# A change to a kernel

A Trainium2 kernel in raw Bass. Each change is traced through the code before it is run; then its result is given, and at the end why.

## The inputs

From the reference program:

~~~python
kernel_name = 'mk_audio_tower_d1_tok_audfeat256_c0a4a2'
~~~

The reference program's inputs, by name, type and shape:

~~~text
x: float32 [128, 1000, 16]
L0_tok_W: float32 [256, 256]
L0_tok_b: float32 [256]
L0_tok_gamma: float32 [256]
L0_tok_beta: float32 [256]
L0_attn_Wq: float32 [256, 256]
L0_attn_bq: float32 [256]
L0_attn_Wk: float32 [256, 256]
L0_attn_bk: float32 [256]
L0_attn_Wv: float32 [256, 256]
L0_attn_bv: float32 [256]
L0_attn_scale: float32 [1]
L0_ffn_router_w1: float32 [256, 128]
L0_ffn_router_b1: float32 [128]
L0_ffn_router_w2: float32 [128, 6]
L0_ffn_router_b2: float32 [6]
L0_ffn_expert_w1: float32 [6, 256, 256]
L0_ffn_expert_b1: float32 [6, 256]
L0_ffn_expert_w2: float32 [6, 256, 256]
L0_ffn_expert_b2: float32 [6, 256]
L0_ffn_expert_w3: float32 [6, 256, 256]
L0_ffn_expert_b3: float32 [6, 256]
~~~

## The kernel

This version passes the check below. Parts that the changes do not touch are left out, as marked.

~~~python
from collections import namedtuple
from contextlib import ExitStack
import numpy as np
import concourse.bass as bass
from concourse import mybir
F32 = mybir.dt.float32
F32R = mybir.dt.float32r
BF16 = mybir.dt.bfloat16
I32 = mybir.dt.int32
U32 = mybir.dt.uint32
ALU = mybir.AluOpType
ACT = mybir.ActivationFunctionType
AX_X = mybir.AxisListType.X
P = 128
BATCH, SEQ, FEAT = 128, 1000, 16
PATCH, STRIDE = 16, 8
TOK = (SEQ - PATCH) // STRIDE + 1
ROWS_X = SEQ * FEAT // P
D = 256
DC = D // P
NE, TOPK = 6, 2
E8 = 8
EPS = 1e-5
GB = 4
G = BATCH // GB
GT = GB * TOK
NTOK = BATCH * TOK
DEPTH = 5
RING = 3
SENT = 4
KEPT = 4
# ... lines 32 to 41 left out
EARLY = 6
DECIDE = 19
NCHUNK = NE * 3 * DC
FIRST_CHUNKS = 4
assert 3 * FIRST_CHUNKS + G - 2 * FIRST_CHUNKS == NCHUNK
SMALL = 2 * DC + D + E8
LN1_N, AV_N, TOPK_N, POS_N = 15, 14, 23, 4
ADDED = 16 * TB
HALF_ADDED = 16 * HB
SPARE = -(-(NH + 2 * NT - NTOK * TOPK // HALF) * HALF // TILE)
YO = 4
TAILS = 8
ROW, EXPERT, NEW_W, NEW_SMALL, ADD_AT, COLS = range(6)
# ... lines 55 to 60 left out
DRAIN = G + 1
# ... lines 62 to 72 left out
def wait(eng, sem, value):
    if value <= 0:
        return
    eng.wait_ge(sem, value)
def wait_apart(eng, sem, value, passed):
    eng.wait_ge(sem, value)
    eng.sem_inc(passed, 1)
def audio_tower(nc, x, tok_w, tok_b, tok_gamma, tok_beta, wq, bq, wk, bk, wv, bv, scale,
                rw1, rb1, rw2, rb2, eweights, esmall, out):
    with ExitStack() as ctx:
        def sb(name, shape, dt=F32):
            return ctx.enter_context(nc.sbuf_tensor(name, shape, dt))
        def sem(name):
            return ctx.enter_context(nc.semaphore(name))
        banks = [ctx.enter_context(nc.psum_tensor(f"bank{i}", [P, 512], F32)) for i in range(8)]
        rows_dram = nc.dram_tensor("expert_rows", [NE * REGION + SPARE * TILE, REC], F32, kind="Internal").ap()
        split_dram = nc.dram_tensor("split_weights", [NCHUNK, P, 2 * D], F32, kind="Internal").ap()
        tab_dram = nc.dram_tensor("tile_table", [NT, COLS], I32, kind="Internal").ap()
        half_dram = nc.dram_tensor("half_table", [NH, HCOLS], I32, kind="Internal").ap()
        ident = sb("ident", [P, P])
# ... lines 93 to 99 stand in the diff
        gamma_bc, beta_bc = sb("gamma_bc", [P, D]), sb("beta_bc", [P, D])
        bq_col, bk_col, score_col = (sb(n, [P, DC]) for n in ("bq_col", "bk_col", "score_col"))
        key_sum, shift_col, key_bias, rest_col = (sb(n, [P, DC]) for n in ("key_sum", "shift_col", "key_bias", "rest_col"))
# ... lines 103 to 109 left out
        h = sb("h", [P, KEPT, GB, D])
        rec = sb("rec", [P, SENT, GB, REC])
        stats = sb("stats", [P, 3, GB, 6])
        mv = sb("mv", [P, 3, GB, 2])
        square = sb("square", [P, D])
        tok_mean, bias_mean = sb("tok_mean", [P, DC]), sb("bias_mean", [P, 1])
        vareps = sb("vareps", [P, 3, GB])
        rstd = sb("rstd", [P, 3, GB])
        nmr = sb("nmr", [P, 2, GB])
# ... lines 119 to 165 left out
        with ExitStack() as part_a:
            def sba(name, shape, dt=F32):
# ... lines 168 to 174 stand in the diff
            y = sba("y", [P, GB, D])
            xn1 = sba("xn1", [P, GB, D])
            xn1T_hi, xn1T_lo = sba("xn1T_hi", [P, DC, GT], F32R), sba("xn1T_lo", [P, DC, GT], F32R)
            xn1T = sba("xn1T", [P, 2, DC, GT])
            qT = sba("qT", [P, DC, GT])
            v_sb = sba("v_sb", [P, GB, D])
            probs = sba("probs", [P, GB, TOK + 1])
            pT = sba("pT", [P, GB * TOK])
            xn2T = sba("xn2T", [P, DC, GT])
            rhT = sba("rhT", [P, GT])
# ... lines 185 to 190 left out
        yo = sb("yo", [P, YO, TB, D])
        gsel = sb("gsel", [P, TB, E8])
# ... lines 193 to 199 stand in the diff
            "txT_ps", "tx_act", "tx_lo", "h1_ps", "h1_v", "h1_split", "h2_ps", "h2_v", "h2_split",
            "tail_kept", "y_ps", "y_dve", "y_gated", "dve_passed", "pool_passed", "sp_passed",
# ... lines 202 to 204 left out
        h2_stored = [sem(f"h2_stored{i}") for i in range(KEPT)]
        scattered = [sem(f"scattered{i}") for i in range(SENT)]
        raw_loaded = [sem(f"raw_loaded{i}") for i in range(RING)]
        w_stored = [sem(f"w_stored{i}") for i in range(RING)]
        rows_loaded = [sem(f"rows_loaded{i}") for i in range(SLOTS)]
# ... lines 210 to 216 stand in the diff
                return ()
            if it < FIRST_CHUNKS:
# ... lines 219 to 221 left out
        def deviations(it):
            return 2 * (it + 2)
        def uses(slot, ring):
            return (G - slot + ring - 1) // ring
        def pipeline(step):
            def straight(it):
                def group_of(s):
                    g = it - s
                    return (g, g % RING, g // RING) if 0 <= g < G else None
# ... lines 231 to 235 left out
        def bank_read(eng, *uses):
            for s, g, count in uses:
                if 0 <= g < G:
                    eng.wait_ge(s, count)
                    return
# ... lines 241 to 282 left out
        def _(sp):
            def const(dst, src):
                sp.dma_start(dst, src).then_inc(S["const_loaded"], 16)
            def load_x(g):
                wait(sp, S["xT_low"], g - RING + 1)
                sp.dma_start(x_in[:, g % RING, :], x[:, bass.ds(g * (GB * ROWS_X), GB * ROWS_X)]
                             ).then_inc(x_loaded[g % RING], 16)
            def load_chunk(n):
                wait(sp, S["w_low"], n - RING + 1)
                sp.dma_start(raw_w[:, n % RING, :], eweights[bass.ds(n, 1), :, :].rearrange("o p n -> (o p) n")
# ... lines 293 to 301 stand in the diff
            const(rw2_sb[:], rw2)
            const(rb2_bc[:], rb2.to_broadcast([P, NE]))
# ... lines 304 to 306 left out
            def spare_rows(i):
                if i < 2:
                    sp.dma_start(out[NTOK + i * TILE:NTOK + (i + 1) * TILE, :].rearrange("(p j) n -> p j n", p=P),
                                 pad_rows[:, :, 0:D]).then_inc(S["dummy_cleared"], 16)
                else:
                    at = NE * REGION + (i - 2) * TILE
                    src = pad_rows[:] if i % 2 == 0 else xg[:, 0, :, :]
                    sp.dma_start(rows_dram[at:at + TILE, :].rearrange("(p j) n -> p (j n)", p=P),
                                 src.rearrange("p j n -> p (j n)")).then_inc(S["dummy_cleared"], 16)
            load_x(1)
            def step(it, group_of):
# ... lines 318 to 326 left out
                for n in chunks_of(it):
                    sp.wait_ge(S["w_high"], n + 1)
                    sp.wait_ge(S["w_low"], n + 1)
# ... lines 330 to 334 left out
                if group_of(2):
                    g, slot, rnd = group_of(2)
                    sp.wait_ge(S["av"], g * AV_N + 1 + GB)
# ... lines 338 to 344 stand in the diff
                    early_rows(it - (DRAIN - 7))
                if DRAIN - 5 <= it < DRAIN - 5 + WSLOTS:
# ... lines 347 to 480 left out
                sp.wait_ge(y_added[i], (NT - i + 1) // 2 * ADDED)
            sp.wait_ge(S["half_added"], NH * HALF_ADDED)
# ... lines 483 to 496 stand in the diff
                               pattern=[[-1, P]], channel_multiplier=1).then_inc(done, 1)
            pool.iota(iota8[:], [[1, E8]], base=0, channel_multiplier=0,
                      allow_small_or_imprecise_dtypes=True).then_inc(done, 1)
            pool.iota(tokid[:], [[TOK, GB]], base=0, channel_multiplier=1,
                      allow_small_or_imprecise_dtypes=True).then_inc(done, 1)
            pool.iota(place[:, RING - 1, GB, :], [[REGION, E8]], base=0, channel_multiplier=0,
                      allow_small_or_imprecise_dtypes=True).then_inc(done, 1)
            pool.iota(t_iota[:], [[-1, SLOTS + 1]], base=-EARLY, channel_multiplier=1,
                      allow_small_or_imprecise_dtypes=True).then_inc(done, 1)
            pool.iota(t_base[:], [[REGION, E8]], base=0, channel_multiplier=0,
                      allow_small_or_imprecise_dtypes=True).then_inc(done, 1)
            pool.iota(t_pair[:], [[0, 1]], base=-1, channel_multiplier=1).then_inc(done, 1)
            pool.memset(t_zero[:], 0.0).then_inc(done, 1)
# ... lines 510 to 516 stand in the diff
                      channel_multiplier=TB).then_inc(done, 1)
            pool.memset(picked[:], 0.0).then_inc(done, 1)
            def inverse_std(norms, ready, n):
                count = len(range(NORMS)[norms])
                pool.tensor_scalar(vareps[0:TOK, norms, :], mv[0:TOK, norms, :, 1], EPS, None, ALU.add).then_inc(ready, 1)
                pool.wait_ge(ready, n * 2 + 1)
                pool.tensor_tensor(rstd[0:TOK, norms, :], vareps[0:TOK, norms, :],
                                   neghalf[0:TOK, :].unsqueeze(1).to_broadcast([TOK, count, GB]), ALU.pow
# ... lines 525 to 531 left out
                        rec[0:TOK, slot, j, :], None).then_inc(scattered[slot], 16)
            def step(it, group_of):
                xa, x0, x2, x4, x5 = (group_of(s) for s in (-1, 0, 2, 4, 5))
                if x0:
                    g, slot, rnd = x0
                    wait(pool, S["xn1_ready"], g * GB)
                    wait_apart(pool, S["ln1"], g * LN1_N + 2 + 3 * GB, S["pool_passed"])
                    inverse_std(slice(1, 2), S["rstd2"], g)
                if x5:
                    scatter(x5[0], range(5, 8))
                if xa:
                    g, slot, rnd = xa
                    wait_apart(pool, S["squares"], (g + 1) * GB, S["pool_passed"])
                if x2:
                    g, slot, rnd = x2
                    wait(pool, S["xn2_ready"], g * GB)
                    wait_apart(pool, S["av"], g * AV_N + 1 + 3 * GB, S["pool_passed"])
                if xa or x2:
                    inverse_std(slice(0, NORMS, 2) if xa and x2 else slice(0, 1) if xa else slice(2, NORMS),
                                S["rstd13"], it + 1)
                if x4:
                    g, slot, rnd = x4
                    pool.wait_ge(S["pos"], (g + 1) * POS_N)
# ... lines 555 to 578 left out
            def add_half(t):
# ... lines 580 to 582 left out
                wait_apart(pool, y_added[0], even, S["pool_passed"])
                wait_apart(pool, y_added[1], odd, S["pool_passed"])
                add_rows(t, S["half_added"])
            def add_rows(t, landing):
                wait_apart(pool, S["y_gated"], gated_up_to(t.q + 1), S["pool_passed"])
# ... lines 588 to 591 left out
            for t in ORDER:
                if t.half:
                    add_half(t)
                else:
# ... lines 596 to 602 stand in the diff
                return mm
            one = ones_r[:].bitcast(F32)
            def fold_weights():
                pe.wait_ge(S["const_loaded"], N_CONST)
# ... lines 607 to 618 left out
                for c in range(DC):
                    mm = pe.matmul(banks[2][0:1, 0:D], one[:, 0:1], proj_raw["v"][:, c, :],
                                   start=(c == 0), stop=(c == DC - 1))
                mm.then_inc(S["fold_ps"], 1)
            def fold_rest():
# ... lines 624 to 628 left out
                for c in range(DC):
                    mm = pe.matmul(banks[3][:, DC:DC + 1], one, rest_col[:, c:c + 1], start=(c == 0), stop=(c == DC - 1))
                mm.then_inc(S["fold_ps"], 1)
            def step(it, group_of):
                xa, x1, x2, x3, x4 = (group_of(s) for s in (-1, 1, 2, 3, 4))
                if it == 1:
                    pe.wait_ge(S["bv_ready"], 1)
                if x1:
                    g, slot, rnd = x1
                    for c in range(DC):
                        bank_read(pe, (S["av"], it - 3, (it - 3) * AV_N + 3 + 2 * c), (S["q_sb"], it - 2, (it - 2) * 2 + 2))
                        for j in range(GB):
                            pe.wait_ge(S["xn1_ready"], g * GB + j + 1)
                            mm = pe.transpose(banks[1 + c][:, j * TOK:(j + 1) * TOK],
                                              xn1[0:TOK, j, c * P:(c + 1) * P], ident[0:TOK, 0:TOK])
                        mm.then_inc(S["xn1T_ps"], 1)
                if x2:
                    g, slot, rnd = x2
                    pe.wait_ge(S["q_sb"], g * 2 + 2)
                    bank_read(pe, (S["rh_sb"], it - 4, it - 3), (S["probs_ready"], it - 3, (it - 3) * GB + GB))
                    for j in range(GB):
                        for c in range(DC):
                            mm = pe.matmul(banks[5][0:TOK, j * TOK:(j + 1) * TOK], qT[:, c, j * TOK:(j + 1) * TOK],
# ... lines 652 to 658 stand in the diff
                if it == DRAIN:
                    second_layer(ORDER[0], 6, S["h1_v"], 1)
                if it == DRAIN + 1:
                    first_layer(ORDER[1], 6)
                if it == DRAIN + 2:
                    second_layer(ORDER[1], 4, S["rh_sb"], G - 1)
                if it == 0:
                    fold_weights()
                if xa:
                    g, slot, rnd = xa
                    pe.wait_ge(S["xT_high"], g + 1)
                    pe.wait_ge(S["xT_low"], g + 1)
# ... lines 671 to 686 stand in the diff
                if x3:
                    g, slot, rnd = x3
                    for c in range(DC):
                        if c == 0:
                            bank_read(pe, (S["v_ready"], it - 2, (it - 2) * 2 + 2), (S["pos"], it - 5, (it - 5) * POS_N + 1))
                        else:
                            bank_read(pe, (S["v_ready"], it - 2, (it - 2) * 2 + 1), (S["pT_sb"], it - 3, it - 2))
                        for j in range(GB):
                            pe.wait_ge(S["xn2_ready"], g * GB + j + 1)
                            mm = pe.transpose(banks[3 + c][:, j * TOK:(j + 1) * TOK],
# ... lines 697 to 703 stand in the diff
                    pe.wait_ge(S["xn1T_low"], g * 2 + 2)
                    bank_read(pe, (S["topk"], it - 4, (it - 4) * TOPK_N + 1), (S["q_sb"], it - 2, (it - 2) * 2 + 1))
                    for m in range(DC):
                        for c in range(DC):
                            mm = product(banks[m][:, 0:GT], [proj["q"][:, b, c, m * P:(m + 1) * P] for b in range(2)],
                                         [xn1T_hi[:, c, :], xn1T_lo[:, c, :]], c == 0, c == DC - 1)
                        mm.then_inc(S["q_ps"], 1)
                if x4:
                    g, slot, rnd = x4
                    pe.wait_ge(S["topk"], g * TOPK_N + 17)
                    bank_read(pe, (S["xn2T_sb"], it - 3, (it - 3) * 2 + 1), (S["pos"], it - 5, (it - 5) * POS_N + 1))
                    W = (GB + 1) * E8
                    pe.matmul(banks[3][0:TOK, 0:W], before[0:TOK, 0:TOK], picked[0:TOK, :], start=True, stop=False,
                              skip_group_check=True)
                    for k in range(1, GB + 1):
                        mm = pe.matmul(banks[3][0:TOK, k * E8:W], ones[0:TOK, 0:TOK], picked[0:TOK, 0:W - k * E8],
                                       start=False, stop=(k == GB), skip_group_check=True)
                    mm.then_inc(S["pos_ps"], 1)
                if x2:
                    g, slot, rnd = x2
                    bank_read(pe, (S["xn2T_sb"], it - 3, (it - 3) * 2 + 2), (S["v_ready"], it - 2, (it - 2) * 2 + 1))
                    for j in range(GB):
                        pe.wait_ge(S["probs_ready"], g * GB + j + 1)
                        mm = pe.transpose(banks[4][0:TOK + 1, j * TOK:(j + 1) * TOK], probs[0:TOK, j, :],
                                          ident[0:TOK, 0:TOK])
                    mm.then_inc(S["pT_ps"], 1)
                if x3:
# ... lines 731 to 733 left out
                    for c in range(DC):
                        mm = pe.matmul(banks[5][:, 0:GT], rw1_sb[:, c, :], xn2T[:, c, :],
                                       start=(c == 0), stop=(c == DC - 1))
                    mm.then_inc(S["rh_ps"], 1)
                if x2:
# ... lines 739 to 743 left out
                    for pair in range(2):
                        bank_read(pe, ((S["q_sb"], it - 1, (it - 1) * 2 + 2), (S["xn1T_sb"], it - 1, (it - 1) * 4 + 2))[pair],
                                  (S["av"], it - 3, (it - 3) * AV_N + 3 + 2 * pair))
                        for j in (0, 1):
                            b = 2 * pair + j
                            mm = pe.matmul(banks[1 + pair][0:TOK, j * D:(j + 1) * D], pT[0:TOK + 1, b * TOK:(b + 1) * TOK],
                                           v_sb[0:TOK + 1, b, :], start=True, stop=True)
                        mm.then_inc(S["av_ps"], 1)
                if x3:
# ... lines 753 to 755 left out
                    for j in range(GB):
                        mm = pe.matmul(banks[0][0:TOK, j * E8:j * E8 + NE], rhT[:, j * TOK:(j + 1) * TOK], rw2_sb[:],
# ... lines 758 to 767 left out
                if x1:
# ... lines 769 to 771 left out
                    for pair in range(2):
# ... lines 773 to 777 left out
                        for j in (0, 1):
                            b = 2 * pair + j
                            into = banks[4 - pair][0:TOK, j * D:(j + 1) * D]
                            for c in range(DC):
                                mm = product(into, [t[:, c, b * TOK:(b + 1) * TOK] for t in (xn1T_hi, xn1T_lo)],
                                             [proj["v"][:, b2, c, :] for b2 in range(2)], c == 0, c == DC - 1)
                        mm.then_inc(S["v_ps"], 1)
            def turn(t, at):
                rows_here(pe, t)
                for c in range(DC):
                    if at == 0:
                        pe.wait_ge(S["tx_act"], t.q * 4 - 3 + c)
                    for j in range(t.blocks):
                        mm = pe.transpose(banks[at + c][:, j * P:(j + 1) * P], rows_in(t)[:, j, c * P:(c + 1) * P],
                                          ident[:])
                    mm.then_inc(S["txT_ps"], 1)
            def layer(t, n, bank, hi, lo, read, count, done):
                w, cols = weights_in(t), t.blocks * P
                for m in range(DC):
                    wait(pe, read, count + m)
                    for c in range(DC):
                        for p, (wh, act) in enumerate(((0, hi), (0, lo), (1, hi))):
                            mm = pe.matmul(banks[bank + m][:, 0:cols], w[:, n, c, wh, m * P:(m + 1) * P], act[:, c, 0:cols],
# ... lines 801 to 811 left out
            def third_layer(t):
# ... lines 813 to 815 left out
                for b in range(2):
# ... lines 817 to 820 left out
                    for i in range(each):
                        j = b * each + i
                        for c in range(DC):
                            for p, (act, wh) in enumerate(((h2_hi, 0), (h2_lo, 0), (h2_hi, 1))):
                                mm = pe.matmul(banks[6 + b][:, i * D:(i + 1) * D],
# ... lines 826 to 843 left out
        def _(act):
            def const(dst, src):
                act.dma_start(dst, src).then_inc(S["const_loaded"], 16)
            const(wk_raw[:], wk.rearrange("(c p) n -> p c n", p=P))
            const(proj_raw["v"][:], wv.rearrange("(c p) n -> p c n", p=P))
            for dst, src in ((gamma_bc, tok_gamma), (beta_bc, tok_beta)):
                const(dst[:], src.to_broadcast([P, D]))
            const(bq_col[:], bq)
            const(bk_col[:], bk)
# ... lines 853 to 860 stand in the diff
                    g, slot, rnd = x4
                    act.wait_ge(S["topk"], g * TOPK_N + 3)
# ... lines 863 to 865 left out
                if x1:
                    g, slot, rnd = x1
                    for c in range(DC):
                        act.wait_ge(S["xn1T_ps"], g * 2 + c + 1)
                        wait(act, S["xn1T_low"], g * 2 - 1 + c)
                        act.activation(xn1T[:, g % 2, c, :], banks[1 + c][:, 0:GT], ACT.Identity,
                                       bias=ones_r[:, 0:1].bitcast(F32)).then_inc(S["xn1T_sb"], 1)
# ... lines 873 to 893 left out
                if x3:
                    g, slot, rnd = x3
                    for c in range(DC):
                        act.wait_ge(S["xn2T_ps"], g * 2 + c + 1)
                        act.activation(xn2T[:, c, :], banks[3 + c][:, 0:GT], ACT.Identity).then_inc(S["xn2T_sb"], 1)
                if it == DRAIN:
                    second_values(ORDER[0], 6)
                if x4:
                    g, slot, rnd = x4
                    act.wait_ge(S["topk"], g * TOPK_N + 15)
                    act.activation(gexp[0:TOK, :], gap[0:TOK, :], ACT.Exp).then_inc(S["gate_exp"], 1)
                if xs:
                    g, slot, rnd = xs
                    act.wait_ge(x_loaded[slot], rnd * 16 + 16)
                    wait(act, S["tok_ps"], g * 2)
                    wait(act, S["xT_low"], g)
                    act.activation(xT_hi[:], x_in[:, slot, :], ACT.Identity).then_inc(S["xT_high"], 1)
# ... lines 911 to 927 stand in the diff
                        act.wait_ge(S["folded"], 3)
                    for m in range(DC):
                        act.wait_ge(S["q_ps"], g * 2 + m + 1)
                        act.activation(qT[:, m, :], banks[m][:, 0:GT], ACT.Identity, bias=score_col[:, m:m + 1]
                                       ).then_inc(S["q_sb"], 1)
                if x2:
                    g, slot, rnd = x2
                    act.wait_ge(S["pT_ps"], g + 1)
                    act.activation(pT[0:TOK + 1, :], banks[4][0:TOK + 1, 0:GT], ACT.Identity).then_inc(S["pT_sb"], 1)
# ... lines 937 to 946 left out
                for n in chunks_of(it):
                    act.wait_ge(raw_loaded[n % RING], n // RING * 16 + 16)
# ... lines 949 to 954 stand in the diff
                    act.wait_ge(S["rstd2"], g * 2 + 2)
                    wait(act, S["xn1T_ps"], g * 2)
                    for j in range(GB):
                        act.activation(xn1[0:TOK, j, :], h[0:TOK, g % KEPT, j, :], ACT.Identity,
                                       bias=nmr[0:TOK, 0, j:j + 1], scale=rstd[0:TOK, 1, j:j + 1]
                                       ).then_inc(S["xn1_ready"], 1)
                if it == 0:
                    act.wait_ge(S["const_loaded"], N_CONST)
                    high_halves("v")
                    act.wait_ge(S["fold_sb"], 9)
                    act.activation(proj["q"][:, 0, :, :], qk_raw[:], ACT.Identity).then_inc(S["proj_high"], 1)
                if x1:
                    g, slot, rnd = x1
                    for pair in range(2):
                        act.wait_ge(S["v_ps"], g * 2 + pair + 1)
# ... lines 970 to 975 stand in the diff
                    act.wait_ge(S["txT_ps"], t.q * 2 + c + 1)
                    if c == 0:
                        wait(act, S["tx_lo"], t.q * 2)
                    act.activation(xv[:, c, 0:cols], banks[at + c][:, 0:cols], ACT.Identity).then_inc(S["tx_act"], 1)
                for c in range(DC):
                    act.wait_ge(S["tx_act"], t.q * 4 + 1 + c)
                    act.activation(x_hi[:, c, 0:cols], xv[:, c, 0:cols], ACT.Identity).then_inc(S["tx_act"], 1)
            def first_values(t, bank):
                cols = t.blocks * P
                small_here(act, t)
                for m in range(DC):
                    act.wait_ge(S["h1_ps"], t.q * 2 + m + 1)
                    wait(act, S["h1_split"], t.q * 4 - 2 + 2 * m)
# ... lines 989 to 997 left out
            def gate_rows(t):
                for j in range(t.blocks):
                    act.wait_ge(S["y_dve"], t.q * 4 + 3 + j // (t.blocks // 2))
                    act.activation(sums_out(t)[:, j, :], sums_out(t)[:, j, :], ACT.Identity,
                                   scale=gate_out(t)[:, j:j + 1]).then_inc(S["y_gated"], 1)
# ... lines 1003 to 1013 left out
        def _(v):
            def low_halves(n, high):
# ... lines 1016 to 1025 stand in the diff
                v.tensor_reduce(tok_mean[:], proj_raw["tok"][:], AX_X, ALU.add).then_inc(s, 1)
                v.wait_ge(s, 1)
                v.scalar_tensor_tensor(out=proj_raw["tok"][:], in0=tok_mean[:].unsqueeze(2).to_broadcast([P, DC, D]),
                                       scalar=-1.0 / D, in1=proj_raw["tok"][:], op0=ALU.mult, op1=ALU.add).then_inc(s, 1)
# ... lines 1030 to 1045 stand in the diff
                    v.bn_aggr(mv[R, which, j, :], stats[R, which, j, :]).then_inc(s, 1)
            def fold_weights():
                s = S["fold_sb"]
                v.reciprocal(invs_col[:], scale_col[:]).then_inc(S["invs"], 1)
                v.wait_ge(S["fold_ps"], 1)
                v.tensor_reduce(key_sum[:], banks[0][:].rearrange("p (m n) -> p m n", m=DC), AX_X, ALU.add).then_inc(s, 1)
                v.tensor_tensor(bv_row[:], bias_raw["v"][0:1, :], banks[2][0:1, 0:D], ALU.subtract
                                ).then_inc(S["bv_ready"], 1)
                v.tensor_copy(key_bias[:], banks[1][:, DC:2 * DC]).then_inc(s, 1)
                v.tensor_tensor(rest_col[:], bq_col[:], bk_col[:], ALU.mult).then_inc(s, 1)
                v.wait_ge(s, 1)
                v.tensor_tensor(shift_col[:], banks[1][:, 0:DC], key_sum[:], ALU.subtract).then_inc(s, 1)
# ... lines 1058 to 1075 left out
            def step(it, group_of):
                xs, xa, x0, x1, x2, x3, x4 = (group_of(s) for s in range(-2, DEPTH))
# ... lines 1078 to 1089 left out
                if x1:
                    g, slot, rnd = x1
                    for c in range(DC):
                        v.wait_ge(S["xn1T_sb"], g * 4 + 3 + c)
                        v.tensor_tensor(xn1T_lo[:, c, :], xn1T[:, g % 2, c, :], xn1T_hi[:, c, :].bitcast(F32), ALU.subtract
                                        ).then_inc(S["xn1T_low"], 1)
# ... lines 1096 to 1101 left out
                if x0:
                    g, slot, rnd = x0
                    at = g * LN1_N
# ... lines 1105 to 1122 stand in the diff
                    v.wait_ge(S["pos_ps"], g + 1)
                    wait(v, S["pos"], at)
                    carry = place[R, (slot - 1) % RING, GB, :]
                    v.tensor_tensor(place[R, slot, :, :],
                                    banks[3][R, 0:(GB + 1) * E8].rearrange("p (b e) -> p b e", e=E8),
                                    carry.unsqueeze(1).to_broadcast([TOK, GB + 1, E8]), ALU.add).then_inc(S["pos"], 1)
                if x4 and x4[0] == DECIDE:
                    choose_early(*x4)
                if x4 and x4[0] == G - 1:
                    v.wait_ge(S["pos"], x4[0] * POS_N + 1)
                    v.tensor_copy(pad_at[:], place[0:1, x4[1], GB, :]).then_inc(S["table"], 1)
                if x4:
# ... lines 1135 to 1141 left out
                    v.tensor_reduce(rowf[R, :, :], placed[R, :, :, :], AX_X, ALU.add).then_inc(S["pos"], 1)
                    v.wait_ge(S["pos"], at + 3)
                    wait(v, scattered[g % SENT], g // SENT * (16 * GB * TOPK))
                    v.tensor_copy(row_i[R, g % SENT, :, :], rowf[R, :, :]).then_inc(S["pos"], 1)
                if x2:
                    g, slot, rnd = x2
                    v.wait_ge(S["probs_ready"], g * GB + GB)
                    v.reciprocal(rinv[R, :], probs[R, :, TOK]).then_inc(S["av"], 1)
                if xs:
                    g, slot, rnd = xs
                    v.wait_ge(S["xT_high"], g + 1)
                    v.tensor_tensor(xT_lo[:], x_in[:, slot, :], xT_hi[:].bitcast(F32), ALU.subtract
                                    ).then_inc(S["xT_low"], 1)
# ... lines 1155 to 1168 stand in the diff
                    g, slot, rnd = x2
                    at = g * AV_N
                    v.wait_ge(S["av"], at + 1)
                    for j in range(GB):
                        v.wait_ge(S["av_ps"], g * 2 + j // 2 + 1)
                        v.scalar_tensor_tensor(out=h[R, g % KEPT, j, :],
# ... lines 1175 to 1198 stand in the diff
                    split(ORDER[1], h1v, h1_hi, h1_lo, S["h1_v"], S["h1_split"])
                if x3:
# ... lines 1201 to 1203 left out
            def shifts(g):
                v.wait_ge(S["rstd2"], g * 2 + 2)
                v.scalar_tensor_tensor(out=nmr[R, 0, :], in0=mv[R, 1, :, 0], scalar=-1.0, in1=rstd[R, 1, :],
                                       op0=ALU.mult, op1=ALU.mult).then_inc(S["ln1"], 1)
            def choose_early(g, slot, rnd):
                s = S["early"]
                v.wait_ge(S["pos"], g * POS_N + 1)
                v.tensor_tensor(t_count[R, :], place[R, slot, GB, :], t_base[R, :], ALU.subtract).then_inc(s, 1)
# ... lines 1212 to 1479 left out
~~~

## The check

Each version is built for the chip and then run in the instruction-level simulator with its race detector on. The run must end, and the outputs must be finite and agree with the reference within bounds. A version can fail by a data race, a semaphore race, a deadlock, NaN or inf, wrong values, a read of memory that it has not written, or a refusal by the build. The simulator fills memory that was never written with NaN and refuses most reads of bytes that still belong to an earlier tile.

## Change 1, to the kernel above

~~~diff
--- before.py
+++ after.py
@@ -93,7 +93,7 @@
         before = sb("before", [P, P], BF16)
         ones = sb("ones", [P, P], BF16)
         proj = {n: sb(f"{n}_proj", [P, 2, DC, D], F32R) for n in ("tok", "q", "v")}
-        bias_row = {n: sb(f"{n}_bias", [P, D], F32R) for n in ("tok",)}
+        bias_bc = sb("tok_bias_bc", [P, D])
         ones_r = sb("ones_r", [P, P], F32R)
         rw1_sb = sb("rw1_sb", [P, DC, P])
         rw2_sb = sb("rw2_sb", [P, NE])
@@ -168,7 +168,7 @@
                 return part_a.enter_context(nc.sbuf_tensor(name, shape, dt))
             proj_raw = {n: sba(f"{n}_raw", [P, DC, D]) for n in ("tok", "v")}
             wq_raw, wk_raw, qk_raw = (sba(n, [P, DC, D]) for n in ("wq_raw", "wk_raw", "qk_raw"))
-            bias_raw = {n: sba(f"{n}_bias_raw", [P, D]) for n in ("tok", "v")}
+            bias_raw = {n: sba(f"{n}_bias_raw", [P, D]) for n in ("v",)}
             bv_row = sba("bv_row", [1, D])
             x_in = sba("x_in", [P, RING, GB * ROWS_X])
             xT_hi, xT_lo = sba("xT_hi", [P, GB * ROWS_X], F32R), sba("xT_lo", [P, GB * ROWS_X], F32R)
@@ -193,7 +193,7 @@
         gcol = sb("gcol", [P, YO, TB])
         S = {n: sem(n) for n in (
             "tok_loaded", "tok_bias_loaded", "const_loaded", "centred", "squares", "pool_const", "dve_const", "invs", "proj_high", "proj_low", "bias_zero",
-            "w_high", "w_low", "dummy_cleared", "xT_high", "xT_low", "xn1T_low", "tok_ps", "ln1", "rstd13", "rstd2", "xn1_ready", "xn1T_ps", "xn1T_sb",
+            "w_high", "w_low", "dummy_cleared", "xT_high", "xT_low", "xn1T_low", "tok_ps", "embedded", "ln1", "rstd13", "rstd2", "xn1_ready", "xn1T_ps", "xn1T_sb",
             "fold_ps", "fold_sb", "folded", "bv_ready", "bv_placed", "q_ps", "q_sb", "v_ps", "v_ready", "scores_ps", "score_max", "probs_ready", "pT_ps", "pT_sb",
             "av_ps", "av", "xn2_ready", "xn2T_ps", "xn2T_sb", "rh_ps", "rh_sb", "logits_ps", "topk", "gate_exp",
             "pos_ps", "pos", "early", "table", "pads_written", "tab_kept", "tab_loaded",
@@ -210,7 +210,7 @@
         w_loaded = [[sem(f"w{n + 1}_loaded{i}") for n in range(3)] for i in range(WSLOTS)]
         small_loaded = [sem(f"small_loaded{i}") for i in range(SLOTS)]
         y_added = [sem(f"y_added{i}") for i in range(2)]
-        N_TOK_BIAS = 16 * 2
+        N_TOK_BIAS = 16
         N_CONST = 16 * 13
         def chunks_of(it):
             if it < 0:
@@ -293,9 +293,7 @@
                              ).then_inc(raw_loaded[n % RING], 16)
             load_x(0)
             sp.dma_start(proj_raw["tok"][:], tok_w.rearrange("(c p) n -> p c n", p=P)).then_inc(S["tok_loaded"], 16)
-            sp.wait_ge(S["pool_const"], 1)
-            for r in (0, 32):
-                sp.dma_start(bias_raw["tok"][r:r + 1, :], tok_b).then_inc(S["tok_bias_loaded"], 16)
+            sp.dma_start(bias_bc[:], tok_b.to_broadcast([P, D])).then_inc(S["tok_bias_loaded"], 16)
             const(wq_raw[:], wq.rearrange("(c p) n -> p c n", p=P))
             const(bias_raw["v"][0:1, :], bv)
             const(rw1_sb[:], rw1.rearrange("(c p) n -> p c n", p=P))
@@ -338,7 +336,7 @@
                     sp.dma_start(out[bass.ds(g * GT, GT), :].rearrange("(b p) n -> p b n", p=TOK),
                                  h[0:TOK, g % KEPT, :, :]).then_inc(h2_stored[g % KEPT], 16)
                 if it == DEPTH:
-                    sp.wait_ge(S["pool_const"], 21)
+                    sp.wait_ge(S["pool_const"], 19)
                 if DEPTH <= it < DEPTH + 2 + SPARE:
                     spare_rows(it - DEPTH)
                 if DRAIN - 7 <= it < DRAIN - 5:
@@ -483,14 +481,12 @@
         @block.gpsimd
         def _(pool):
             done = S["pool_const"]
-            pool.memset(bias_raw["tok"][0:33, :], 0.0).then_inc(done, 1)
-            pool.memset(bias_row["tok"][:].bitcast(F32), 0.0).then_inc(done, 1)
             pool.memset(ones_r[:].bitcast(F32), 1.0).then_inc(done, 1)
             pool.memset(neghalf[:], -0.5).then_inc(done, 1)
             pool.memset(ident[:], 0.0).then_inc(done, 1)
             pool.memset(before[:], 0.0).then_inc(done, 1)
             pool.memset(ones[:], 1.0).then_inc(done, 1)
-            pool.wait_ge(done, 7)
+            pool.wait_ge(done, 5)
             pool.affine_select(out=ident[:], in_=ident[:], compare_op=ALU.not_equal, fill=1.0, base=0,
                                pattern=[[-1, P]], channel_multiplier=1).then_inc(done, 1)
             pool.affine_select(out=before[:], in_=before[:], compare_op=ALU.is_ge, fill=1.0, base=0,
@@ -510,7 +506,7 @@
             pool.memset(logits[:], -1e30).then_inc(done, 1)
             pool.memset(pad_rows[:], 0.0).then_inc(done, 1)
             pool.memset(xg[:, 0, :, :], 0.0).then_inc(done, 1)
-            pool.wait_ge(done, 19)
+            pool.wait_ge(done, 17)
             pool.iota(xg[:, 0, :, D + E8:REC].bitcast(I32).rearrange("p j o -> p (j o)"), [[1, TB]], base=NTOK + TILE,
                       channel_multiplier=TB).then_inc(done, 1)
             pool.iota(pad_rows[:, :, D + E8:REC].bitcast(I32).rearrange("p j o -> p (j o)"), [[1, TB]], base=NTOK,
@@ -596,7 +592,7 @@
                     add_tile(t)
         @block.tensor
         def _(pe):
-            pe.wait_ge(S["pool_const"], 17)
+            pe.wait_ge(S["pool_const"], 15)
             def product(bank, lhs, rhs, first, last):
                 for n, (a, b) in enumerate(((0, 0), (0, 1), (1, 0))):
                     mm = pe.matmul(bank, lhs[a], rhs[b], start=(first and n == 0), stop=(last and n == 2))
@@ -652,7 +648,7 @@
                                            xn1T[:, g % 2, c, j * TOK:(j + 1) * TOK], start=(c == 0), stop=(c == DC - 1))
                     mm.then_inc(S["scores_ps"], 1)
                 if it == DRAIN - 2:
-                    pe.wait_ge(S["ln1"], (G - 1) * LN1_N + 2)
+                    pe.wait_ge(S["embedded"], G * 2)
                     turn(ORDER[0], 6)
                 if it == DRAIN - 1:
                     first_layer(ORDER[0], 6)
@@ -671,16 +667,13 @@
                     if it == -1:
                         pe.wait_ge(S["proj_low"], 1)
                     for pair in range(2):
-                        bank_read(pe, (S["ln1"], g - 1, (g - 1) * LN1_N + 1 + pair))
+                        bank_read(pe, (S["embedded"], g - 1, (g - 1) * 2 + 1 + pair))
                         for j in (0, 1):
                             at = (2 * pair + j) * ROWS_X
                             into = banks[6 + pair][0:TOK, j * D:(j + 1) * D]
                             for c in range(DC):
-                                product(into, [t[:, at + c:at + c + TOK] for t in (xT_hi, xT_lo)],
-                                        [proj["tok"][:, b, c, :] for b in range(2)], c == 0, False)
-                            if it == -1:
-                                pe.wait_ge(S["proj_low"], 2)
-                            mm = pe.matmul(into, ones_r[:, 0:TOK], bias_row["tok"][:], start=False, stop=True)
+                                mm = product(into, [t[:, at + c:at + c + TOK] for t in (xT_hi, xT_lo)],
+                                             [proj["tok"][:, b, c, :] for b in range(2)], c == 0, c == DC - 1)
                         mm.then_inc(S["tok_ps"], 1)
                 if it == 0:
                     fold_rest()
@@ -697,7 +690,7 @@
                                               rec[0:TOK, g % SENT, j, c * P:(c + 1) * P], ident[0:TOK, 0:TOK])
                         mm.then_inc(S["xn2T_ps"], 1)
                 if it == 1:
-                    pe.wait_ge(S["proj_low"], 4)
+                    pe.wait_ge(S["proj_low"], 3)
                 if x1:
                     g, slot, rnd = x1
                     pe.wait_ge(S["xn1T_sb"], g * 4 + 4)
@@ -853,8 +846,6 @@
             const(scale_col[:], scale.to_broadcast([P, 1]))
             def high_halves(n):
                 act.activation(proj[n][:, 0, :, :], proj_raw[n][:], ACT.Identity).then_inc(S["proj_high"], 1)
-            def high_bias(n):
-                act.activation(bias_row[n][0:33, :], bias_raw[n][0:33, :], ACT.Identity).then_inc(S["proj_high"], 1)
             def step(it, group_of):
                 xs, xa, x0, x1, x2, x3, x4 = (group_of(s) for s in range(-2, DEPTH))
                 if x4:
@@ -911,17 +902,7 @@
                 if it == -2:
                     act.wait_ge(S["centred"], 2)
                     high_halves("tok")
-                    act.wait_ge(S["centred"], 4)
-                    act.wait_ge(S["pool_const"], 3)
-                    high_bias("tok")
-                if xa:
-                    g, slot, rnd = xa
-                    wait(act, S["rstd13"], deviations(g - 2))
-                    for j in range(GB):
-                        act.wait_ge(S["tok_ps"], g * 2 + j // 2 + 1)
-                        wait(act, S["squares"], g * GB + j)
-                        act.activation(square[0:TOK, :], banks[6 + j // 2][0:TOK, (j % 2) * D:(j % 2 + 1) * D], ACT.Square,
-                                       scale=D ** -0.5, accum_out=mv[0:TOK, 0, j, 1:2]).then_inc(S["squares"], 1)
+                    act.wait_ge(S["pool_const"], 1)
                 if x1:
                     g, slot, rnd = x1
                     if it == 1:
@@ -949,6 +930,8 @@
                     wait(act, w_stored[n % RING], n // RING * 16)
                     act.activation(half_w[:, n % RING, 0, :], raw_w[:, n % RING, :], ACT.Identity
                                    ).then_inc(S["w_high"], 1)
+                if xa:
+                    squares(xa[0], 0)
                 if x0:
                     g, slot, rnd = x0
                     act.wait_ge(S["ln1"], (g + 1) * LN1_N)
@@ -970,6 +953,17 @@
                         act.activation(v_sb[0:TOK, 2 * pair:2 * pair + 2, :],
                                        banks[4 - pair][0:TOK, :].rearrange("p (b n) -> p b n", b=2),
                                        ACT.Identity).then_inc(S["v_ready"], 1)
+                        if pair == 0 and xa:
+                            squares(xa[0], 1)
+                elif xa:
+                    squares(xa[0], 1)
+            def squares(g, pair):
+                wait(act, S["rstd13"], deviations(g - 2))
+                for j in (2 * pair, 2 * pair + 1):
+                    act.wait_ge(S["embedded"], g * 2 + 1 + pair)
+                    wait(act, S["squares"], g * GB + j)
+                    act.activation(square[0:TOK, :], y[0:TOK, j, :], ACT.Square, scale=D ** -0.5,
+                                   accum_out=mv[0:TOK, 0, j, 1:2]).then_inc(S["squares"], 1)
             def read_rows(t, at):
                 cols = t.blocks * P
                 for c in range(DC):
@@ -1016,10 +1010,6 @@
                 v.wait_ge(S["proj_high"], high)
                 v.tensor_tensor(proj[n][:, 1, :, :], proj_raw[n][:], proj[n][:, 0, :, :].bitcast(F32),
                                 ALU.subtract).then_inc(S["proj_low"], 1)
-            def low_bias(n, high):
-                v.wait_ge(S["proj_high"], high)
-                v.tensor_tensor(bias_row[n][32:33, :], bias_raw[n][32:33, :], bias_row[n][32:33, :].bitcast(F32),
-                                ALU.subtract).then_inc(S["proj_low"], 1)
             def centre():
                 s = S["centred"]
                 v.wait_ge(S["tok_loaded"], 16)
@@ -1030,16 +1020,15 @@
             def centre_bias():
                 s = S["centred"]
                 v.wait_ge(S["tok_bias_loaded"], N_TOK_BIAS)
-                v.tensor_reduce(bias_mean[0:33, :], bias_raw["tok"][0:33, :], AX_X, ALU.add).then_inc(s, 1)
+                v.tensor_reduce(bias_mean[:], bias_bc[:], AX_X, ALU.add).then_inc(s, 1)
                 v.wait_ge(s, 3)
-                v.scalar_tensor_tensor(out=bias_raw["tok"][0:33, :], in0=bias_mean[0:33, :].to_broadcast([33, D]),
-                                       scalar=-1.0 / D, in1=bias_raw["tok"][0:33, :], op0=ALU.mult, op1=ALU.add
-                                       ).then_inc(s, 1)
+                v.scalar_tensor_tensor(out=bias_bc[:], in0=bias_mean[:].to_broadcast([P, D]), scalar=-1.0 / D,
+                                       in1=bias_bc[:], op0=ALU.mult, op1=ALU.add).then_inc(s, 1)
             centre()
             R = slice(0, TOK)
-            def statistics(which, src, s, at, g):
+            def statistics(which, src, s, at, made):
                 for j in range(GB):
-                    v.wait_ge(s, at - GB + 1 + j)
+                    v.wait_ge(s, at + made[j])
                     v.bn_stats(stats[R, which, j, :], src(j)).then_inc(s, 1)
                 for j in range(GB):
                     wait_apart(v, s, at + 1 + j, S["dve_passed"])
@@ -1105,18 +1094,34 @@
                     wait(v, h2_stored[g % KEPT], g // KEPT * 16)
                     wait(v, S["xn2_ready"], (g - KEPT + 1) * GB)
                     v.wait_ge(S["rstd13"], deviations(g - 1))
+                    if it == 0:
+                        v.wait_ge(S["const_loaded"], N_CONST)
                     for j in range(GB):
-                        v.wait_ge(S["ln1"], at + 1 + j // 2)
+                        v.wait_ge(S["embedded"], g * 2 + 1 + j // 2)
                         v.scalar_tensor_tensor(out=h[R, g % KEPT, j, :], in0=y[R, j, :], scalar=rstd[R, 0, j:j + 1],
-                                               in1=beta_bc[R, :], op0=ALU.mult, op1=ALU.add).then_inc(S["ln1"], 1)
+                                               in1=gamma_bc[R, :], op0=ALU.mult, op1=ALU.mult).then_inc(S["ln1"], 1)
+                    for pair in range(2):
+                        v.wait_ge(S["ln1"], at + 2 + 2 * pair)
+                        v.tensor_tensor(h[R, g % KEPT, 2 * pair:2 * pair + 2, :], h[R, g % KEPT, 2 * pair:2 * pair + 2, :],
+                                        beta_bc[R, :].unsqueeze(1).to_broadcast([TOK, 2, D]), ALU.add).then_inc(S["ln1"], 1)
                 if x0:
                     g, slot, rnd = x0
-                    statistics(1, lambda j: h[R, g % KEPT, j, :], S["ln1"], g * LN1_N + 2 + GB, g)
+                    statistics(1, lambda j: h[R, g % KEPT, j, :], S["ln1"], g * LN1_N + 2 + GB, (-1, -1, 0, 0))
                 if it == 0:
                     fold_weights()
                     shifts(0)
+                if xa:
+                    g, slot, rnd = xa
+                    for pair in range(2):
+                        v.wait_ge(S["tok_ps"], g * 2 + pair + 1)
+                        v.tensor_tensor(y[R, 2 * pair:2 * pair + 2, :],
+                                        banks[6 + pair][R, :].rearrange("p (b n) -> p b n", b=2),
+                                        bias_bc[R, :].unsqueeze(1).to_broadcast([TOK, 2, D]), ALU.add
+                                        ).then_inc(S["embedded"], 1)
                 if x4:
                     gates(*x4)
+                if x0 and it > 0:
+                    shifts(x0[0])
                 if x4:
                     g, slot, rnd = x4
                     at = g * POS_N
@@ -1155,14 +1160,12 @@
                 if it == -2:
                     low_halves("tok", 1)
                     centre_bias()
-                    low_bias("tok", 2)
-                    v.wait_ge(S["pool_const"], 22)
+                    v.wait_ge(S["pool_const"], 20)
+                    v.wait_ge(S["centred"], 4)
                 for n in chunks_of(it):
                     v.wait_ge(S["w_high"], n + 1)
                     v.tensor_tensor(half_w[:, n % RING, 1, :], raw_w[:, n % RING, :],
                                     half_w[:, n % RING, 0, :].bitcast(F32), ALU.subtract).then_inc(S["w_low"], 1)
-                if x0 and it > 0:
-                    shifts(x0[0])
                 if it == DRAIN - 2:
                     rows_low(ORDER[0])
                 if x2:
@@ -1175,24 +1178,13 @@
                                                in0=banks[1 + j // 2][R, (j % 2) * D:(j % 2 + 1) * D],
                                                scalar=rinv[R, j:j + 1], in1=h[R, g % KEPT, j, :],
                                                op0=ALU.mult, op1=ALU.add).then_inc(S["av"], 1)
-                    statistics(2, lambda j: h[R, g % KEPT, j, :], S["av"], at + 1 + GB, g)
+                    statistics(2, lambda j: h[R, g % KEPT, j, :], S["av"], at + 1 + GB, range(1 - GB, 1))
                 if it == DRAIN - 1:
                     split(ORDER[0], h1v, h1_hi, h1_lo, S["h1_v"], S["h1_split"])
-                if xa:
-                    g, slot, rnd = xa
-                    at = g * LN1_N
-                    if it == -1:
-                        v.wait_ge(S["const_loaded"], N_CONST)
-                    for pair in range(2):
-                        v.wait_ge(S["squares"], g * GB + 2 * pair + 2)
-                        v.tensor_tensor(y[R, 2 * pair:2 * pair + 2, :],
-                                        banks[6 + pair][R, :].rearrange("p (b n) -> p b n", b=2),
-                                        gamma_bc[R, :].unsqueeze(1).to_broadcast([TOK, 2, D]), ALU.mult
-                                        ).then_inc(S["ln1"], 1)
                 if it == 0:
                     fold_rest()
-                    low_halves("v", 3)
-                    v.wait_ge(S["proj_high"], 4)
+                    low_halves("v", 2)
+                    v.wait_ge(S["proj_high"], 3)
                     v.tensor_tensor(proj["q"][:, 1, :, :], qk_raw[:], proj["q"][:, 0, :, :].bitcast(F32),
                                     ALU.subtract).then_inc(S["proj_low"], 1)
                 if it == DRAIN + 1:
~~~

### Trace

Step 1. The hunks in order.
- `bias_row` (F32R) becomes permanent `bias_bc` [P, D], the same 1 KiB per partition.
- `bias_raw` loses "tok", so part_a is 1 KiB shorter.
- Semaphore `embedded` is added.
- `N_TOK_BIAS` goes from 32 to 16.
- SP: a wait and two row loads become one broadcast load.
- SP waits `pool_const` 19 instead of 21.
- Pool: two memsets go; waits 7→5 and 19→17.
- PE: `pool_const` 17→15; banks 6 and 7 are guarded by `embedded`; the bias matmul goes; `proj_low` 4→3.
- Act: `high_bias` goes; `squares` reads `y` and runs later, in two halves.
- DVE: `low_bias` goes; `centre_bias` covers 128 partitions; `statistics` takes `made`; gamma and beta are applied in x0; a new xa block writes `y`; `shifts` moves earlier; `proj_high` 3, 4 → 2, 3.

Step 2. `pool_const`. New order: five memsets with ones_r first (1–5), two affine_selects (6, 7), iota8, tokid, place, t_iota, t_base, t_pair (8–13), t_zero 14, logits 15, pad_rows 16, xg 17, two iotas 18 and 19, picked 20. PE's 15 covers ident, before and ones. Act's 1 covers ones_r. SP's 19 covers both index iotas before `spare_rows`. DVE's 20 is all. Each renumbering matches its producer.

Step 3. Bias path. Who writes `bias_bc` before its first read? The SP load, `tok_b.to_broadcast([P, D])`, fills all partitions and adds 16. `centre_bias` waits for 16 and reduces to `bias_mean` (centred 3). It waits `centred` 3, then updates in place (4). `centre` gave 1 and 2. The first embed is at it = -1, after `v.wait_ge(S["centred"], 4)` at it = -2. The removed SP wait protected only the zeroed `bias_raw["tok"]`, which no printed line still names.

Step 4. `proj_high` and `proj_low`. High increments are tok 1, v 2, q 3. DVE waits 1, 2 and 3 for the same items. Low increments are tok 1, v 2, q 3, and PE waits 3 at it = 1. The dropped `proj_low` 2 belonged to the bias matmul. Counts agree.

Step 5. Token matmul. With DC = 2, c = 0 starts the group and c = 1 stops it through `product(..., c == 0, c == DC - 1)`. Half j = 1 starts in the same bank after half j = 0 is finished. The Trainium skill's PSUM page says a start clears written bits and not data, so the first half survives. `mm` is the last product of j = 1, so `tok_ps` counts one per pair.

Step 6. Banks 6 and 7. DVE waits `tok_ps` g*2+pair+1 before reading. PE for group g waits `embedded` (g-1)*2+1+pair. For g = 1, pair 1, that is 2, the second embed of group 0. The last group, G-1, embeds at it = G-2 and brings the count to 2G; `turn` at DRAIN-2 = G-1 waits exactly that. Act's squares no longer touch these banks, so they need no guarding there.

Step 7. `ln1` layout. LN1_N = 15. The four gamma ops give 1–4. The beta adds wait 2 and 4 and give 5 and 6. `statistics` gets at = base+6 with made (-1, -1, 0, 0), so bn_stats j = 0, 1 wait 5 and j = 2, 3 wait 6. They give 7–10; bn_aggr waits 7–10 and gives 11–14; `shifts` gives 15. Pool waits 2+3*GB = 14, and act waits (g+1)*15. For the `av` statistics, at = base+5 with range(-3, 1) waits 2, 3, 4, 5, one per h row. All sums close, and each same-engine read-after-write has a completion wait.

Step 8. Can embed of group g overwrite `y` while group g-1 is still read? At it = 5 DVE embeds group 6. The DVE readers of group 5 are the four gamma ops; bn_stats waited for count 6, which follows them. The act readers are the squares of group 5. DVE x0 at it = 5 first waits `rstd13` deviations(4) = 12. Pool reaches 12 only after step 4, where it waits `squares` 6*GB, all of group 5. That chain orders act's reads before the write. At it = -1 there is no older reader.

Step 9. Other reuse. mv[:, 0]: squares of group 6 wait deviations(4), the pool step that read group 5. rstd[:, 0]: pool rewrites it only after squares of group 6, which wait `embedded`, issued after bn_stats had waited for the gamma ops. `square` is serialised by `wait(act, S["squares"], g * GB + j)`. nmr[0]: `shifts` waits `rstd2`, and pool before that waits `xn1_ready` g*GB, so act's readers are finished.

Step 10. Gamma and beta. The wait for N_CONST moves from it = -1 to it = 0, before the first gamma op and before `fold_weights`. At it = -1 the embed uses only `bias_bc`. No printed reader precedes the moved wait.

Step 11. Is there a cycle? In step it, DVE's embed needs PE's xa. PE before xa needs `xn1_ready`, `q_sb`, `xT_high` and `xT_low` from step it-1, and at it = 0 `fold_weights`. Embed sits before `gates`, yet PE's xa does not wait on `topk`. Act's early waits on `topk` are met before embed. `shifts` needs pool's x0 only, which is first in pool's step and waits on `ln1` 14. Act's second squares half sits after `v_ps` pair 0; PE's path there may need `pos`, which DVE reaches after `shifts` without needing that half. Pool finishes step it late, but `rstd13` is next used in step it+1 by the printed DVE line. No cycle appears. At it = -1 and 0, x1 is absent and the `elif xa` branch runs the second half, so all four squares are made.

Step 12. At it = 0, DVE's `fold_weights` now stands before the embed of group 1, and act waits `embedded` before `fold_sb` 9. PE issues its first fold before xa, and its xa needs only embeds of group 0. Lines 1058–1075 are left out; nothing printed turns this into a loop.

Step 13. Operands. The embed has one PSUM input, and the PSUM page allows one per VectorE instruction. The gamma and beta ops take two SBUF inputs both starting at partition 0, so the quadrant warning of the VectorE page is not met. Square reads SBUF with an accumulator output, which is ordinary.

Step 14. Values. Weights and bias are both centred, so `y` has mean zero and accum of y²/D is its variance; h = y*rstd*gamma + beta, as before. Part_a addresses behind `bias_raw["tok"]` shift down 1 KiB; part of what later reuses that space is in left-out lines 185–190, so that overlap cannot be traced in full. The count of semaphores, one more, is also not fully visible.

Step 15. Weighing. No fault is found on printed lines. The riskiest new access is act's read of `y` in `squares` against DVE's next embed, closed by `v.wait_ge(S["rstd13"], deviations(g - 1))` through pool's wait on `squares`. The residue is the shifted part_a layout. The forecast is that the version should pass.

Verdict before the run: it passes the check (chance of passing: 82 in 100).

### Result

The version passed the check. It also gave the right result on a Trainium2 chip.

## Why change 1 passed

A near version failed with a data race:

~~~text
RaceCondition: Single-core race (core 0)
READ(nmr) without proper synchronization with prior op WRITE(nmr) which is DVE instruction #65, but this READ is only synchronized with DVE instructions through #64.
Prior Instruction I-27549 : DVE TensorScalarPtr wait:S[rstd2]>=4 out=[dt.float32@nmr_set:[[8, 124], [1, 4]]] in=[dt.float32@mv_set+8:[[24, 124], [2, 4]], -1, dt.float32@rstd_set+4:[[12, 124], [1, 4]]] op0=AluOpType.mult reverse0=False op1=AluOpType.mult reverse1=False apply_transpose=False is_tensor_scalar_addr=False is_scalar_tensor_tensor=True is_tensor_tensor_scan=False negate_second_output=False  update:S[ln1]++1
[cut]
~~~

From that version to this one (the hunks that bear on the fault; 4 others are left out):

~~~diff
--- before.py
+++ after.py
@@ -46,5 +46,5 @@
 assert 3 * FIRST_CHUNKS + G - 2 * FIRST_CHUNKS == NCHUNK
 SMALL = 2 * DC + D + E8
-LN1_N, AV_N, TOPK_N, POS_N = 17, 14, 23, 4
+LN1_N, AV_N, TOPK_N, POS_N = 15, 14, 23, 4
 ADDED = 16 * TB
 HALF_ADDED = 16 * HB
@@ -194,5 +194,5 @@
         S = {n: sem(n) for n in (
             "tok_loaded", "tok_bias_loaded", "const_loaded", "centred", "squares", "pool_const", "dve_const", "invs", "proj_high", "proj_low", "bias_zero",
-            "w_high", "w_low", "dummy_cleared", "xT_high", "xT_low", "xn1T_low", "tok_ps", "ln1", "rstd13", "rstd2", "xn1_ready", "xn1T_ps", "xn1T_sb",
+            "w_high", "w_low", "dummy_cleared", "xT_high", "xT_low", "xn1T_low", "tok_ps", "embedded", "ln1", "rstd13", "rstd2", "xn1_ready", "xn1T_ps", "xn1T_sb",
             "fold_ps", "fold_sb", "folded", "bv_ready", "bv_placed", "q_ps", "q_sb", "v_ps", "v_ready", "scores_ps", "score_max", "probs_ready", "pT_ps", "pT_sb",
             "av_ps", "av", "xn2_ready", "xn2T_ps", "xn2T_sb", "rh_ps", "rh_sb", "logits_ps", "topk", "gate_exp",
@@ -961,5 +961,5 @@
                 wait(act, S["rstd13"], deviations(g - 2))
                 for j in (2 * pair, 2 * pair + 1):
-                    act.wait_ge(S["ln1"], g * LN1_N + 1 + pair)
+                    act.wait_ge(S["embedded"], g * 2 + 1 + pair)
                     wait(act, S["squares"], g * GB + j)
                     act.activation(square[0:TOK, :], y[0:TOK, j, :], ACT.Square, scale=D ** -0.5,
@@ -1118,5 +1118,5 @@
                                         banks[6 + pair][R, :].rearrange("p (b n) -> p b n", b=2),
                                         bias_bc[R, :].unsqueeze(1).to_broadcast([TOK, 2, D]), ALU.add
-                                        ).then_inc(S["ln1"], 1)
+                                        ).then_inc(S["embedded"], 1)
                 if x4:
                     gates(*x4)
~~~

It could most easily break at the count guarding `nmr`. In a middle trip DVE issues the embed of group g+1, then `gates`, then `shifts(g)`. Act reads `nmr` after `act.wait_ge(S["ln1"], (g + 1) * LN1_N)`.

In the near version the embeds also incremented `ln1`, with `LN1_N` 17. At it = 1 the count stands at 33 after group 1's statistics. The two embeds of group 2 raise it to 34 and 35, and `shifts(1)` only makes 36. Act's wait for group 1 is 2*17 = 34, so the next group's embeds meet it. The message matches: the unsynchronised write is the `nmr` write with `wait:S[rstd2]>=4`, which is `g * 2 + 2` at g = 1. Cover "through #64" is likely the second embed: act's squares there waited `g * LN1_N + 1 + pair` = 35.

In the passing version the embeds increment `embedded`, and `ln1` carries only 4 + 2 + 8 + 1 = 15 per group. The fifteenth is `shifts(g)`, and the next `ln1` increment comes from a later gamma op. So (g + 1)*15 cannot be met without `shifts(g)`.

The rule, from code and message: a threshold proves a write only if no other increment can fill the count first. This version passed both simulator and chip; the near version on a chip: not run.

The trace in hindsight. The forecast was right. Step 7 decided it: it counted gamma, beta, statistics and `shifts` to 15 and matched act's `(g+1)*15`. Step 7 did not ask whether group g+1's embed, now issued before `shifts(g)`, could fill that count; Step 9 treated only the rewrite of `nmr` after act's reads. Step 15 ranked `y` as the riskiest access, while the near version shows that `nmr` was the one a small difference broke. Step 12 rested on left-out lines, as did the part_a layout and the semaphore total in Step 14; the pass settles those three doubts for this version.

To carry over. When a change issues a later group's work ahead of an earlier group's last step on the same engine, recount each shared semaphore in issue order, and check that no threshold can be reached by the later group's increments.
